# A change to a kernel

A Trainium2 kernel in raw Bass. Each change is traced through the code before it is run; then its result is given, and at the end why.

## The inputs

From the reference program:

~~~python
kernel_name = 'mk_cond_resid_d2_seqx_r4_2a4fdc'
~~~

The reference program's inputs, by name, type and shape:

~~~text
x: float32 [2, 1024, 256]
itok_B_0_2: int32 [2]
itok_B_0_15: int32 [2]
L0_cond_expert_wi: float32 [4, 256, 1024]
L0_cond_expert_wo: float32 [4, 1024, 256]
L0_cond_share_wi: float32 [3, 256, 1024]
L0_cond_share_wo: float32 [3, 1024, 256]
L0_cond_gate_vecs: float32 [3, 4]
L0_cond_gate_w1: float32 [1024, 256]
L0_cond_gate_w2: float32 [256, 4]
L1_cond_fc1_w: float32 [1024, 256]
L1_cond_fc1_b: float32 [1024]
L1_cond_fc2_w: float32 [192, 1024]
L1_cond_fc2_b: float32 [192]
L1_cond_experts_w: float32 [16, 64, 1024]
L1_cond_experts_b: float32 [16, 64]
~~~

## The kernel

This version passes the check below. Parts that the changes do not touch are left out, as marked.

~~~python
import concourse.bass as bass
from concourse import mybir
from contextlib import ExitStack
def residual_moe_program(nc, x, itok_gate, itok_part, expert_wi, expert_wo, share_wi, share_wo, gate_vecs,
                         gate_w1, gate_w2, fc1_w, fc1_b, fc2_w, fc2_b, experts_w, experts_b, out):
    f32 = mybir.dt.float32
    f32r = mybir.dt.float32r
    i32 = mybir.dt.int32
    ALU = mybir.AluOpType
    ACT = mybir.ActivationFunctionType
    AX = mybir.AxisListType
    P = 128
    B, S, D = x.shape
    F = share_wi.shape[2]
    SHARED = fc2_w.shape[0]
    NSH = share_wi.shape[0]
    NE = expert_wi.shape[0]
    NPART = experts_w.shape[0]
    T = 512
    TB = S // T
    DK = D // P
    NF = F // P
    J = NF // 2
    SHARPNESS = 10.0
    REST = SHARED - P
    Q = 32
    NQ = P // Q
    DJ, SJ = D // Q, SHARED // Q
    PASSES = [(0, 0, "share", 0), (0, 1, "share", 0), (1, 0, "share", 1), (1, 1, "share", 1),
              (2, 0, "first", None), (3, 0, "second", None), (4, 0, "share", 2), (4, 1, "share", 2),
              (5, 1, "first", None), (6, 1, "second", None), (7, 0, "last", None), (7, 1, "last", None)]
    NP = len(PASSES)
    NS = J * NP
    FIRST_PASS = [0, 2, 4, 5, 6, 8, 9, 10]
    NSETS = len(FIRST_PASS)
    L1_SET = NSETS - 1
# ... lines 37 to 46 left out
    BLOCK = {"11": (1, 0), "12": (1, 1), "21": (0, 0), "22": (0, 1)}
    USED = ["11", "21", "22", "12"]
    SUMS = ["U2", "U3", "22", "21", "12"]
    RING = 5
# ... lines 51 to 57 left out
    HOME = {"11": 0, "22": 0, "21": 1, "12": 2}
# ... lines 59 to 64 left out
    def made_count(s, blk):
        return 4 * s + made_of(s).index(blk) + 1
    def used_count(s, blk):
        return 4 * s + USED.index(blk) + 1
    def ring(s, blk):
        return (made_count(s, blk) - 1) % RING
    def set_count(m, j):
        return J * m + 1 + (j if m else [1, 2, 3, 0].index(j))
# ... lines 73 to 75 left out
    with ctx:
        def sb(name, shape, dt=f32):
            return ctx.enter_context(nc.sbuf_tensor(name, shape, dt))
        def sem(name):
            return ctx.enter_context(nc.semaphore(name))
        stage_up = sb("stage_up", [P, J, 8, P])
# ... lines 82 to 84 left out
        wd_hi = sb("wd_hi", [P, NF, D], f32r)
        wd_lo = sb("wd_lo", [P, NF, D], f32r)
# ... lines 87 to 89 left out
        hid_hi = sb("hid_hi", [P, RING, T], f32r)
        hid_lo = sb("hid_lo", [P, RING, T], f32r)
# ... lines 92 to 94 left out
        mix = sb("mix", [P, B * TB, DK, T])
        spill = sb("spill", [P, 2 * DK, T])
        back = sb("back", [P, 4, T])
        home = sb("home", [P, 4, T])
# ... lines 99 to 103 left out
        gate_part = sb("gate_part", [P, B, D])
# ... lines 105 to 108 left out
        b2 = sb("b2", [P, B, DK])
# ... lines 110 to 121 left out
        gate = sb("gate", [P, B, 4])
        table = sb("table", [P, 1])
        held = nc.dram_tensor("held_share", [NSH, B, TB, P, DK * T], f32, kind="Internal").ap()
# ... lines 125 to 135 stand in the diff
        MIX_ORDER = [[0, 1, 2, 3], [0, 2, 3, 1]]
        one = [back[:, i, :] for i in range(4)]
        two = [spill[:, i, :] for i in range(4)]
        MIX_HOME = [[one, one, two, one],
                    [two, [half(0, 0), half(0, 1), half(1, 0), half(1, 1)], one, [home[:, i, :] for i in range(4)]]]
        T_HOME = [one, one, [x_raw[:, :]] + one[:3], two]
        def x_home(q):
            if q == 1:
                return tuple(spill[:, i, :] for i in range(4))
            return tuple(mix[:, TB * X_BATCH[q] + t, k, :] for t in range(TB) for k in range(DK))
        def x_of(q, op):
            b11, b21, _, b22 = x_home(q)
# ... lines 148 to 150 left out
            return 4 * (q - 2) + MIX_ORDER[q - 2].index(block) + 1
        def bank(name):
            return ctx.enter_context(nc.psum_tensor(name, [P, T], f32))
# ... lines 154 to 161 stand in the diff
        dn_loaded = [sem(f"dn_loaded{j}") for j in range(J)]
        raw_in = [sem(f"raw_in{i}") for i in range(2)]
        turned = sem("turned")
# ... lines 165 to 169 left out
        bias_loaded = sem("bias_loaded")
        out_stored = sem("out_stored")
        held_out = [sem(f"held_out{t}") for t in range(TB)]
# ... lines 173 to 189 left out
        wu_ready = sem("wu_ready")
# ... lines 191 to 199 left out
        hid_ready = sem("hid_ready")
        down_done = sem("down_done")
        out_taken = [sem(f"out_taken{t}") for t in range(TB)]
# ... lines 203 to 210 left out
        gate_exp_done = sem("gate_exp_done")
        third_done = sem("third_done")
        part_done = sem("part_done")
# ... lines 214 to 228 stand in the diff
        UP_SPLIT = {J * (FIRST_PASS[m] - 1) + 1 + j: (m, j) for m in range(1, NSETS) for j in range(J)}
        DN_SPLIT = {J * (FIRST_PASS[m] - 1) + 2 + j: (m, j) for m in range(1, NSETS) for j in range(J)}
        UP_SPLIT.update({0: (0, 2), 1: (0, 3), 2: (0, 0)})
# ... lines 232 to 236 left out
        KEEP_AT = [11, 14, 17, 20, 22]
        LATE_22 = [41, 44]
        MIX = {29: 0, 31: 1, 33: 2, 35: 3}
# ... lines 240 to 250 stand in the diff
            def load_pair(j, wi, wo):
                cols = slice(2 * j * P, (2 * j + 2) * P)
                for k in range(DK):
                    sp.dma_start(stage_up[:, j, 2 * k:2 * k + 2, :],
                                 wi[k * P:(k + 1) * P, cols].rearrange("p (f c) -> p f c", c=P))\
                        .then_inc(up_loaded[j], 16)
            def load_pair_down(j, wi, wo):
                cols = slice(2 * j * P, (2 * j + 2) * P)
                sp.dma_start(stage_dn[:, 2 * j:2 * j + 2, :], wo[cols, :].rearrange("(f p) d -> p f d", p=P))\
                    .then_inc(dn_loaded[j], 16)
            x_rows = x.rearrange("b (n p) d -> p (b n) d", p=P)
            for t in range(TB):
# ... lines 263 to 273 left out
            def load_x(t):
                src = x[1, t * T:(t + 1) * T, :].rearrange("(j i) (k q c) -> i j k q c", i=Q, k=DK, q=NQ)
                for k in range(DK):
                    for q in range(NQ):
                        dst = mix[q * Q:(q + 1) * Q, TB + t, k, :].rearrange("i (j c) -> i j c", c=Q)
                        sp.dma_start(dst, src[:, :, k, q, :]).then_inc(x_blocks[t], 16)
# ... lines 280 to 289 left out
            col = lambda v: v.rearrange("(p a) -> p a", a=1)
            with nc.allow_non_contiguous_dma(reason="biases, one element a partition"):
                sp.dma_start(b1[:, :], fc1_b.rearrange("(f p) -> p f", p=P)).then_inc(bias_loaded, 16)
                for b in range(B):
# ... lines 294 to 297 left out
                    sp.dma_start(b2[:, b, 0:1], col(fc2_b[0:P])).then_inc(bias_loaded, 16)
                    sp.dma_start(b2[0:REST, b, 1:2], col(fc2_b[P:SHARED])).then_inc(bias_loaded, 16)
                    sp.dma_start(b2[REST:P, b, 1:2], experts_b[bass.ds(e_idx[b], 1), :].rearrange("a p -> p a"))\
                        .then_inc(bias_loaded, 16)
            def expert(e, b):
                at = bass.ds(t_idx[b] + e, 1)
                return (expert_wi[at, :, :].rearrange("a d f -> (a d) f"),
                        expert_wo[at, :, :].rearrange("a f d -> (a f) d"))
            def source(m):
                p = FIRST_PASS[m]
                _, b, kind, i = PASSES[p]
# ... lines 309 to 311 left out
            def load_raw(j):
# ... lines 313 to 320 left out
                for q in range(NQ):
                    part = slice(q * Q, (q + 1) * Q)
                    if j == J:
                        src = experts_w[bass.ds(e_idx[1], 1), :, :]\
# ... lines 325 to 331 left out
                    for f in range(2):
                        cols = slice((2 * j + f) * P + q * Q, (2 * j + f) * P + (q + 1) * Q)
                        sp.dma_start(dn[part, f, 0:SJ, :], fc2_w[:, cols].rearrange("(d i) c -> i d c", i=Q))\
                            .then_inc(raw_in[1], 16)
                        sp.dma_start(dn[part, f, SJ:DJ, :], experts_w[bass.ds(e_idx[0], 1), :, cols]
                                     .rearrange("a (d i) c -> i (a d) c", i=Q)).then_inc(raw_in[1], 16)
            def keep_turned(j):
                sp.wait_ge(turned, 2 * j + (2 if j < J else 1))
                if j < J:
                    sp.dma_start(held_up[j], back[:, 2, :]).then_inc(turned_out[0], 16)
                    sp.dma_start(held_dn[j], back[:, 3, :]).then_inc(turned_out[1], 16)
                else:
                    sp.dma_start(held_rows, back[:, 3, :]).then_inc(turned_out[1], 16)
# ... lines 345 to 353 left out
            def load_rows():
                sp.wait_ge(wd_ready, dn_count(L1_SET, 0))
                sp.dma_start(rows_v, held_rows.rearrange("p (f c) -> p f c", f=NF)).then_inc(rows_in, 16)
            def keep_x(b):
                sp.wait_ge(x_back if b else raw_kept, 4)
                src = spill[:, :, :] if b else mix[:, 0:TB, :, :].rearrange("p t k n -> p (t k) n")
                sp.dma_start(held_x[b].rearrange("n p t -> p n t"), src).then_inc(x_out[b], 16)
            def load_back(b, o):
# ... lines 362 to 372 left out
                elif b == 0:
                    sp.wait_ge(mix_step, 1 if o == 1 else 2)
                elif o == 0:
                    sp.wait_ge(mix_step, 3)
                elif o == 1:
                    sp.wait_ge(wu_ready, set_count(L1_SET, 1))
                elif o == 2:
                    sp.wait_ge(x_ready_pool[2], len(LOW_POOL[2]))
                    sp.wait_ge(x_ready[2], len(LOW_DVE[2]))
                for i in [2, 3, 0, 1]:
                    src = held[i, b, t, :, k * T:(k + 1) * T] if i < NSH else held_x[b, block]
                    sp.dma_start(MIX_HOME[b][o][i], src).then_inc(held_in[4 * b + o], 16)
            def hold(p, t):
                _, b, _, i = PASSES[p]
                sp.wait_ge(out_taken[t], evacuated(t, p))
                sp.dma_start(held[i, b, t], spill[:, DK * t:DK * (t + 1), :].rearrange("p k n -> p (k n)"))\
                    .then_inc(held_out[t], 16)
            def store_blocks(n):
                t, k = divmod(n, DK)
                dst = out[0, t * T:(t + 1) * T, :].rearrange("(j i) (k q c) -> i j k q c", i=Q, k=DK, q=NQ)
                sp.wait_ge(y_back, n + 1)
# ... lines 394 to 415 stand in the diff
                    hold(p - 1, 1)
                if it == 1:
                    keep_x(0)
                    keep_x(1)
                    sp.wait_ge(wu_ready, set_count(0, 1))
# ... lines 421 to 423 left out
                if it - 1 in UP_SPLIT and UP_SPLIT[it - 1][0] < L1_SET:
                    m, n = UP_SPLIT[it - 1]
                    sp.wait_ge(wu_ready, set_count(m, n))
                    if m + 1 < L1_SET:
# ... lines 428 to 430 left out
                if it - 1 in DN_SPLIT and DN_SPLIT[it - 1][0] < L1_SET:
                    m, n = DN_SPLIT[it - 1]
                    sp.wait_ge(wd_ready, dn_count(m, n))
                    if m + 1 < L1_SET:
# ... lines 435 to 455 left out
                    load_back(1, 2)
                if it == 40:
# ... lines 458 to 477 stand in the diff
                a21, a11, a22, a12, s1, s2, s3, s4 = (stage_up[:, j, i, :] for i in range(8))
                before = 4 * (set_count(m, j) - 1)
                pool.wait_ge(up_loaded[j], 32 * (m + 1))
                pool.tensor_tensor(s1, a21, a22, ALU.add).then_inc(w_sums, 1)
# ... lines 482 to 486 left out
            def up_low(m, j):
                pool.wait_ge(wu_hi_done, set_count(m, j))
                pool.tensor_tensor(wu_lo[:, j, :, :], stage_up[:, j, 1:8, :], wu_hi[:, j, :, :].bitcast(f32),
                                   ALU.subtract).then_inc(wu_ready, 1)
            def down_low(m, j):
                fs = slice(2 * j, 2 * j + 2)
                pool.wait_ge(wd_hi_done, dn_count(m, j))
                pool.tensor_tensor(wd_lo[:, fs, :], stage_dn[:, fs, :], wd_hi[:, fs, :].bitcast(f32),
                                   ALU.subtract).then_inc(wd_ready, 1)
            def rows_low(j):
                fs = slice(2 * j, 2 * j + 2)
                pool.wait_ge(rows_hi_done, j + 1)
                pool.tensor_tensor(wd_lo[:, fs, SHARED:D], rows_v[:, fs, :], wd_hi[:, fs, SHARED:D].bitcast(f32),
                                   ALU.subtract).then_inc(rows_ready, 1)
            def x_sum(q, op):
# ... lines 502 to 505 left out
                elif op == X_T1:
                    pool.wait_ge(mix_step, max(mixed(q, 0), mixed(q, 2)))
                elif op == X_T4:
                    pool.wait_ge(mix_step, mixed(q, 1))
                else:
                    pool.wait_ge(mix_step, max(mixed(q, 2), mixed(q, 3)))
                    if q == 2:
                        pool.wait_ge(mix_step, 4)
                if op in (X_T2, X_T4):
                    pool.wait_ge(t_made[q], 1 if op == X_T2 else 2)
                dst, a, b = {X_T1: (t1, b12, b11), X_T2: (t2, b22, t1), X_T3: (t3, b22, b12), X_T4: (t4, b21, t2)}[op]
                pool.tensor_tensor(dst, a, b, ALU.subtract).then_inc(t_made[q], 1)
# ... lines 518 to 521 left out
            def mixture(b, o):
                _, _, third, whole = MIX_HOME[b][o]
                pool.wait_ge(third_done, 4 * b + o + 1)
                pool.tensor_tensor(third, third, whole, ALU.add).then_inc(part_done, 1)
# ... lines 526 to 590 left out
        def _(pe):
            def product(ps, hi_w, lo_w, hi_m, lo_m, start, stop):
                pe.matmul(ps, hi_w, hi_m, start=start, stop=False, skip_group_check=True)
                pe.matmul(ps, hi_w, lo_m, start=False, stop=False, skip_group_check=True)
                return pe.matmul(ps, lo_w, hi_m, start=False, stop=stop, skip_group_check=True)
# ... lines 596 to 600 left out
            def turn_x(t, h):
                pe.wait_ge(x_loaded[2 * t + h], 16)
                for k in range(DK):
                    for j in range(2 * h, 2 * h + 2):
                        mm = pe.transpose(out_ps[t][k][:, j * P:(j + 1) * P], nat_x[:, t, j, k * P:(k + 1) * P],
                                          ident[:, :])
                    if h:
                        mm.then_inc(x_turned, 1)
            def first(t):
# ... lines 610 to 627 left out
                for k in range(DK):
                    b, op = x_at[k]
                    pe.wait_ge(first_x, 2 * t + k + 1)
                    for blk, ps in zip(blocks, banks):
                        mm = pe.matmul(ps[:, :], wu_hi[:, J - 1, 2 * k + BLOCK[blk][0], :], x_lo[:, b, op, :],
                                       start=False, stop=k == DK - 1, skip_group_check=True)
                        if k == DK - 1:
                            mm.then_inc(up_done, 1)
            def up(s, name):
                if s >= NS:
                    return
                p, j = divmod(s, J)
                m, b, _, _ = PASSES[p]
                w, op, n, start, stop = PRODUCTS[name]
                if name == "P1":
                    if p == FIRST_PASS[m] or p == 1 and j == 0:
                        pe.wait_ge(wu_ready, set_count(m, j))
                    pe.wait_ge(hid_ready, made_count(s - 1, "22" if s > 1 else "11"))
                if name == "P6":
                    pe.wait_ge(hid_ready, made_count(s - 1, "21"))
                if name == "P5":
                    pe.wait_ge(hid_ready, made_count(s - 1, "12" if s > 1 else "22"))
# ... lines 650 to 655 left out
                if name == "P3":
                    pe.wait_ge(sum_done, sum_count(s, "22"))
                if s in X_STEP:
# ... lines 659 to 693 stand in the diff
                        if p == FIRST_PASS[m]:
                            pe.wait_ge(wd_ready, dn_count(m, j))
                        if p == NP - 1:
                            pe.wait_ge(rows_ready, j + 1)
                    pe.wait_ge(hid_ready, made_count(s, blk))
                    if j == 0 and p and blk in ("11", "22"):
                        pe.wait_ge(out_taken[t], evacuated(t, p - 1))
                if s == 0 and blk in ("11", "22"):
# ... lines 702 to 718 stand in the diff
                down(0, "11", 1)
                down(0, "21", 0)
                down(0, "21", 1)
                up(1, "P1")
                up(1, "P6")
                down(0, "22", 0)
                up(1, "P2")
                up(1, "P7")
                down(0, "22", 1)
                up(1, "P5")
                down(0, "12", 0)
# ... lines 730 to 735 stand in the diff
                down(it, "11", 1)
                up(it + 1, "P6")
                down(it, "21", 0)
                down(it, "21", 1)
                up(it + 1, "P2")
                down(it, "22", 0)
                up(it + 1, "P7")
                up(it + 1, "P5")
                down(it, "22", 1)
                up(it + 1, "P4")
                down(it, "12", 0)
                up(it + 1, "P3")
                down(it, "12", 1)
            def gate_first(b):
# ... lines 750 to 752 left out
                for half in range(DK):
                    mm = pe.matmul(aux_ps[:, half * P:(half + 1) * P], gate_part[:, b, half * P:(half + 1) * P],
                                   ones[:, :], start=True, stop=True)
                mm.then_inc(gate_up, 1)
            def gate_second(b):
# ... lines 758 to 760 left out
                for half in range(DK):
                    mm = pe.matmul(aux_ps[:, 0:4], gate_hid[:, half, :], gw2[:, half, :],
                                   start=(half == 0), stop=(half == DK - 1))
                mm.then_inc(gate_logits, 1)
            def warm(n):
                for _ in range(n):
# ... lines 767 to 775 left out
            for it in range(NS):
                if it == 0:
                    first_operands()
# ... lines 779 to 784 stand in the diff
                    up(it + 1, "P1")
                else:
                    up(it + 1, "P1")
                    if it == 40:
                        gate_second(1)
                    down(it, "11", 0)
                up(it + 1, "P6")
                down(it, "11", 1)
                up(it + 1, "P2")
                down(it, "21", 0)
# ... lines 795 to 797 left out
                down(it, "21", 1)
                up(it + 1, "P5")
                down(it, "22", 0)
# ... lines 801 to 803 left out
                down(it, "22", 1)
                up(it + 1, "P3")
                down(it, "12", 0)
# ... lines 807 to 810 left out
        def _(act):
# ... lines 812 to 816 left out
            def high(s, blk):
                c, _ = BLOCK[blk]
                f = 2 * (s % J) + c
                if s == 0:
                    act.wait_ge(up_done, up_count(0, blk))
                    src = [up_ps[0], up_ps[1], up_ps[2], aux_ps][USED.index(blk)][:, :]
                else:
# ... lines 824 to 827 left out
                    src = up_ps[HOME[blk]][:, :]
                if s >= L1_STEP:
                    g = s - L1_STEP
                    if g == 0 and blk == "11":
                        act.wait_ge(bias_loaded, 16 * (1 + 3 * B))
                    act.activation(src, src, ACT.Gelu, bias=b1[:, f:f + 1]).then_inc(gelu_done, 1)
                    act.wait_ge(gelu_done, 4 * g + made_of(s).index(blk) + 1)
                n = made_count(s, blk) - 1 - RING
                if n >= 0:
                    act.wait_ge(down_done, used_count(n // 4, made_of(n // 4)[n % 4]))
                dst = hid_hi[:, ring(s, blk), :]
                if s < L1_STEP:
                    act.activation(dst, src, ACT.Relu).then_inc(hi_done, 1)
# ... lines 841 to 849 left out
            def down_high(m, j):
                fs = slice(2 * j, 2 * j + 2)
                act.wait_ge(dn_loaded[j], 16 * (m + 1))
                if m:
                    act.wait_ge(down_done, used_count(J * (FIRST_PASS[m] - 1) + j, "12"))
                act.copy(wd_hi[:, fs, :], stage_dn[:, fs, :]).then_inc(wd_hi_done, 1)
            def rows_high(j):
# ... lines 857 to 859 left out
                act.wait_ge(down_done, used_count(J * L1_PASS + j, "12"))
                act.copy(wd_hi[:, fs, SHARED:D], rows_v[:, fs, :]).then_inc(rows_hi_done, 1)
            def x_highs(q, *ops):
                for op in ops:
# ... lines 864 to 868 left out
                    else:
                        act.wait_ge(mix_step, mixed(q, {X_B11: 0, X_B21: 1, X_B22: 3}[op]))
                    act.copy(x_hi[:, X_BATCH[q], op, :], x_of(q, op)).then_inc(xhi_done[q], 1)
            def third(b, o):
                act.wait_ge(gate_step, GATE_STEPS * (b + 1))
                at = MIX_HOME[b][o][2]
                act.wait_ge(held_in[4 * b + o], 16 * 4)
                act.activation(at, at, ACT.Copy, scale=gate[:, b, 3:4]).then_inc(third_done, 1)
            def scaled(o):
                t, k = divmod(MIX_ORDER[1][o], DK)
                if o:
                    act.wait_ge(mix_step, 4 + o)
                else:
                    act.wait_ge(gate_step, GATE_STEPS * B)
                act.wait_ge(out_taken[t], evacuated(t, GATE_PASSES[1][-1]))
                act.activation(aux_ps[:, :], mix[:, TB + t, k, :], ACT.Copy, scale=gate[:, 1, 0:1])\
                    .then_inc(scaled_done, 1)
            def take_out(p, t):
                _, b, kind, i = PASSES[p]
                s = J * p + J - 1
                act.wait_ge(down_done, used_count(s, "21" if t == 0 else "12"))
                if kind == "share":
# ... lines 891 to 899 left out
                    for k in range(DK):
                        op = act.copy(spill[:, DK * t + k, :], out_ps[t][k][:, :])
                else:
# ... lines 903 to 905 left out
                        act.wait_ge(x_out[0], 16)
                    for k in range(DK):
# ... lines 908 to 919 stand in the diff
                    .then_inc(gate_exp_done, 1)
            def gate_relu(b):
                act.wait_ge(gate_up, b + 1)
                act.activation(gate_hid[:, :, :].rearrange("p k n -> p (k n)"), aux_ps[:, 0:DK * P], ACT.Relu)\
                    .then_inc(gate_hid_done, 1)
            def first_high(n):
# ... lines 926 to 928 left out
                act.copy(x_hi[:, b, op, :], out_ps[t][k][:, :]).then_inc(first_x_hi, 1)
            def keep_raw(n):
# ... lines 931 to 935 left out
                act.copy(mix[:, t, k, :], out_ps[t][k][:, :]).then_inc(raw_kept, 1)
# ... lines 937 to 939 left out
            w0 = stage_up[:, 0, 0:4, :].rearrange("p s c -> p (s c)")
# ... lines 941 to 957 left out
            for it in range(NS):
# ... lines 959 to 982 left out
                if it == 4:
                    act.wait_ge(pair_step, 2 * B)
                    for b in range(B):
                        act.activation(pair_exp[:, b, :], gv[:, b, :], ACT.Exp, scale=SHARPNESS,
                                       bias=pair_bias[:, b:b + 1]).then_inc(pair_exp_done, 1)
# ... lines 988 to 1013 left out
                    take_out(p, 0)
                if s < NS:
# ... lines 1016 to 1024 stand in the diff
                    x_highs(1, X_T3, X_T4, X_B22)
                if it == 28:
# ... lines 1027 to 1038 left out
                    third(1, 1)
                if it == 41:
                    scaled(2)
# ... lines 1042 to 1051 stand in the diff
                if name == "U2":
                    dve.wait_ge(p1_saved, s)
                    dve.wait_ge(up_done, up_count(s, "P6"))
                    if s > 1:
                        dve.wait_ge(sum_done, sum_count(s - 1, "12"))
                    out_, ps, other = u2, up_ps[1], p1_copy
                elif name == "U3":
                    dve.wait_ge(up_done, up_count(s, "P7"))
                    dve.wait_ge(sum_done, sum_count(s, "U2"))
                    out_, ps, other = u3, up_ps[1], u2
                elif name == "22":
                    dve.wait_ge(up_done, up_count(s, "P5"))
                    dve.wait_ge(sum_done, sum_count(s, "U3"))
                    dve.wait_ge(hid_ready, made_count(s, "11"))
                    out_, ps, other = up_ps[0], up_ps[2], u3
                elif name == "21":
                    dve.wait_ge(up_done, up_count(s, "P4"))
                    out_, ps, other = up_ps[1], up_ps[1], u2
                else:
                    dve.wait_ge(up_done, up_count(s, "P3"))
                    out_, ps, other = up_ps[2], up_ps[2], u2
                dve.tensor_tensor(out_[:, :], ps[:, :], other[:, :], ALU.add).then_inc(sum_done, 1)
            def low(s, blk):
                dve.wait_ge(hi_done, made_count(s, blk))
                n = ring(s, blk)
                hi = hid_hi[:, n, :].bitcast(f32)
                src = up_ps[HOME[blk]] if s else [up_ps[0], up_ps[1], up_ps[2], aux_ps][USED.index(blk)]
                if s < L1_STEP:
                    dve.scalar_tensor_tensor(out=hid_lo[:, n, :], in0=src[:, :], scalar=0.0, in1=hi, op0=ALU.max,
                                             op1=ALU.subtract).then_inc(hid_ready, 1)
                else:
                    dve.tensor_tensor(hid_lo[:, n, :], src[:, :], hi, ALU.subtract).then_inc(hid_ready, 1)
            def take_out(p, t):
                _, b, kind, _ = PASSES[p]
                s = J * p + J - 1
                dve.wait_ge(down_done, used_count(s, "21" if t == 0 else "12"))
                if kind == "last" and b == 0 and t == 0:
                    dve.wait_ge(bias_loaded, 16 * (1 + 3 * B))
                for k in range(DK):
                    dst = mix[:, TB * b + t, k, :]
                    if kind == "second":
                        if k == 0:
                            dve.wait_ge(out_taken[t], evacuated(t, p - 1))
                        op = dve.scalar_tensor_tensor(out=dst, in0=out_ps[t][k][:, :], scalar=pair_w[:, b, 1:2],
                                                      in1=dst, op0=ALU.mult, op1=ALU.add)
                    else:
# ... lines 1098 to 1123 stand in the diff
                    dve.tensor_reduce(pair_max[:, b:b + 1], gv[:, b, 0:4], AX.X, ALU.max).then_inc(pair_step, 1)
                dve.wait_ge(pair_step, B)
                dve.tensor_scalar(pair_bias[:, :], pair_max[:, :], -SHARPNESS, None, ALU.mult).then_inc(pair_step, B)
            def pair_weight_steps():
                dve.wait_ge(pair_exp_done, B)
                for b in range(B):
                    dve.tensor_reduce(pair_sum[:, b:b + 1], pair_exp[:, b, 0:4], AX.X, ALU.add)\
# ... lines 1131 to 1137 left out
            def token():
                p = GATE_PASSES[1][-1]
                b = PASSES[p][1]
                dve.wait_ge(down_done, used_count(J * p + J - 1, "21"))
                dve.wait_ge(out_taken[0], evacuated(0, p - 1))
                for k in range(DK):
                    dve.scalar_tensor_tensor(out=gate_token[:, k:k + 1], in0=out_ps[0][k][:, 0:1],
                                             scalar=pair_w[:, b, 1:2], in1=mix[:, TB * b, k, 0:1], op0=ALU.mult,
                                             op1=ALU.add).then_inc(token_done, 1)
            def gate_terms(p):
                _, b, kind, i = PASSES[p]
# ... lines 1149 to 1151 left out
                else:
                    dve.wait_ge(out_taken[0], evacuated(0, p))
                if p == 0:
                    dve.wait_ge(gw_loaded, 32)
                for k in range(DK):
                    count = DK * GATE_PASSES[b].index(p) + k
                    if kind == "share":
                        n, col = DK * (1 + i) + k, spill[:, k, 0:1]
                    elif last:
                        n, col = k, gate_token[:, k:k + 1]
                    else:
                        n, col = k, mix[:, TB * b, k, 0:1]
                    part = gate_part[:, b, :]
# ... lines 1165 to 1171 left out
            def gate_maximum(b):
                dve.wait_ge(gate_logits, b + 1)
                dve.tensor_reduce(gate_max[:, b:b + 1], aux_ps[:, 0:4], AX.X, ALU.max).then_inc(gate_step, 1)
# ... lines 1175 to 1185 left out
            def mixture(b, o, *steps):
                t, k = divmod(MIX_ORDER[b][o], DK)
                at = mix[:, TB * b + t, k, :]
                s0, s1, s2, _ = MIX_HOME[b][o]
# ... lines 1190 to 1229 left out
            def first_sum(op):
                t1, t2, t3, t4 = T_HOME[0]
                if op == X_T1:
                    dve.wait_ge(raw_kept, 3)
                    dst, a, b = t1, mix[:, 1, 0, :], mix[:, 0, 0, :]
                elif op == X_T2:
                    dve.wait_ge(t_made[0], 1)
                    dst, a, b = t2, out_ps[1][1][:, :], t1
                elif op == X_T3:
                    dst, a, b = t3, out_ps[1][1][:, :], mix[:, 1, 0, :]
                else:
                    dve.wait_ge(t_made[0], 2)
                    dst, a, b = t4, mix[:, 0, 1, :], t2
# ... lines 1243 to 1255 left out
            def turn(j):
# ... lines 1257 to 1259 left out
                if j < J:
                    dve.wait_ge(raw_in[0], 16 * NQ * DK * (j + 1))
                    dve.transpose(back[:, 2, :], back[:, 0, :]).then_inc(turned, 1)
                    dve.wait_ge(raw_in[1], 16 * NQ * 4 * (j + 1))
                else:
                    dve.wait_ge(raw_in[1], 16 * NQ * (4 * J + DJ - SJ))
                dve.transpose(back[:, 3, :], back[:, 1, :]).then_inc(turned, 1)
            dve.wait_ge(up_loaded[0], 32)
            dve.tensor_copy(wu_hi[:, J - 1, 0:4, :], stage_up[:, 0, 0:4, :]).then_inc(first_hi, 1)
# ... lines 1269 to 1284 left out
            for it in range(NS):
# ... lines 1286 to 1291 left out
                if s < NS:
# ... lines 1293 to 1311 left out
                if it == 43:
                    take_out(10, 0)
                if it == 41:
# ... lines 1315 to 1323 stand in the diff
                if s < NS:
                    total(s, "U3")
                    if it == 0 or s >= L1_STEP:
# ... lines 1327 to 1339 left out
                    mixture(1, 3, 1)
                if s < NS:
                    total(s, "21")
# ... lines 1343 to 1349 stand in the diff
                    total(s, "12")
                if it == 28:
                    gate_maximum(0)
                if s < NS:
# ... lines 1354 to 1375 left out
                    x_lows(3, X_T3)
                if it in TURN_AT:
                    turn(TURN_AT.index(it))
# ... lines 1379 to 1388 stand in the diff
def kernel(**inputs):
    import numpy as _np
    import concourse.bacc as _bacc
# ... lines 1392 to 1395 left out
    for name in _INS:
        a = _np.ascontiguousarray(inputs[name])
        arrays[f"in_{name}_dram"] = a
        args.append(nc.dram_tensor(f"in_{name}_dram", a.shape, _mybir.dt.from_np(a.dtype), kind="ExternalInput").ap())
    x = inputs['x']
    args.append(nc.dram_tensor("out_0_dram", x.shape, _mybir.dt.float32, kind="ExternalOutput").ap())
# ... lines 1402 to 1404 left out
~~~

## The check

Each version is built for the chip and then run in the instruction-level simulator with its race detector on. The run must end, and the outputs must be finite and agree with the reference within bounds. A version can fail by a data race, a semaphore race, a deadlock, NaN or inf, wrong values, a read of memory that it has not written, or a refusal by the build. The simulator fills memory that was never written with NaN and refuses most reads of bytes that still belong to an earlier tile.

## Change 1, to the kernel above

~~~diff
--- before.py
+++ after.py
@@ -125,11 +125,8 @@
         held_x = nc.dram_tensor("held_x", [B, TB * DK, P, T], f32, kind="Internal").ap()
         held_up = nc.dram_tensor("held_up", [J, P, 4 * P], f32, kind="Internal").ap()
         held_dn = nc.dram_tensor("held_dn", [J, P, 2 * D], f32, kind="Internal").ap()
-        held_x1 = nc.dram_tensor("held_x1", [T, D], f32, kind="Internal").ap()
         held_rows = nc.dram_tensor("held_rows", [P, NF * (D - SHARED)], f32, kind="Internal").ap()
         nat_x = mix[:, :, :, :].rearrange("p t k n -> p t (k n)").rearrange("p t (j d) -> p t j d", d=D)
-        out_rows = out.rearrange("b (n p) d -> p (b n) d", p=P)
-        nat_y = stage_up[:, :, :, :].rearrange("p j s c -> p j (s c)").rearrange("p t (j d) -> p t j d", d=D)
         rows_v = stage_dn[:, 0:2, :].rearrange("p f d -> p (f d)").rearrange("p (f c) -> p f c", f=NF)
         def half(j, i):
             return stage_up[:, j, 4 * i:4 * i + 4, :].rearrange("p s c -> p (s c)")
@@ -154,8 +151,9 @@
         up_ps = [bank(f"up_ps{i}") for i in range(3)]
         out_ps = [[bank(f"out_ps{t}{k}") for k in range(DK)] for t in range(TB)]
         aux_ps = bank("aux_ps")
-        ROWS_PS = [(out_ps[1][0], 0), (out_ps[1][0], D), (out_ps[1][1], 0), (aux_ps, 0)]
-        LAST_ROWS = [(0, 2), (2, 1), (3, 1)]
+        LAST = [(0, 0, 0, T), (0, 1, 0, T), (1, 0, 0, T), (1, 1, 0, T // 2), (1, 1, T // 2, T)]
+        def last_parts(t, k):
+            return [(aux_ps if c0 else out_ps[t][k], c0, c1) for u, h, c0, c1 in LAST if (u, h) == (t, k)]
         x_loaded = [sem(f"x_loaded{t}") for t in range(2 * TB)]
         x_blocks = [sem(f"x_blocks{t}") for t in range(TB)]
         up_loaded = [sem(f"up_loaded{j}") for j in range(J)]
@@ -214,15 +212,9 @@
         scaled_done = sem("scaled_done")
         mix_part = sem("mix_part")
         mix_step = sem("mix_step")
-        biased = sem("biased")
-        x1_turned = sem("x1_turned")
-        x1_out = sem("x1_out")
-        x1_in = sem("x1_in")
         y_back = sem("y_back")
         x1_added = sem("x1_added")
         last_done = sem("last_done")
-        rows_done = sem("rows_done")
-        y_done = sem("y_done")
         GATE_STEPS = 5
         GATE_TERMS = (1 + NSH) * DK
         GATE_PASSES = [[0, 2, 5, 6], [1, 3, 7, 9]]
@@ -240,11 +232,12 @@
         block = ctx.enter_context(nc.Block())
         def evacuated(t, p):
             return p + 1
-        def store_last(engine, k):
-            dst = out[1, 0:T, :].rearrange("(j i) (k q c) -> i j k q c", i=Q, k=DK, q=NQ)
-            engine.wait_ge(y_back, 4 + k + 1)
-            for q in range(NQ):
-                src = home[q * Q:(q + 1) * Q, k, :].rearrange("i (j c) -> i j c", c=Q)
+        def store_last(engine, n, *parts):
+            t, k, c0, c1 = LAST[n]
+            dst = out[1, t * T + c0:t * T + c1, :].rearrange("(j i) (k q c) -> i j k q c", i=Q, k=DK, q=NQ)
+            engine.wait_ge(y_back, 4 + n + 1)
+            for q in parts:
+                src = home[q * Q:(q + 1) * Q, DK * t + k, c0:c1].rearrange("i (j c) -> i j c", c=Q)
                 engine.dma_start(dst[:, :, k, q, :], src).then_inc(out_stored, 16)
         @block.sync
         def _(sp):
@@ -394,22 +387,6 @@
                 for q in range(NQ):
                     src = half(t, k)[q * Q:(q + 1) * Q, :].rearrange("i (j c) -> i j c", c=Q)
                     sp.dma_start(dst[:, :, k, q, :], src).then_inc(out_stored, 16)
-            def turn_x1(k):
-                dst = held_x1.rearrange("(j i) (k q c) -> i j k q c", i=Q, k=DK, q=NQ)
-                sp.wait_ge(x1_turned, k + 1)
-                for q in range(NQ):
-                    src = back[q * Q:(q + 1) * Q, k, :].rearrange("i (j c) -> i j c", c=Q)
-                    sp.dma_start(dst[:, :, k, q, :], src).then_inc(x1_out, 16)
-            def load_x1():
-                sp.wait_ge(x1_out, 16 * NQ * DK)
-                sp.wait_ge(wu_ready, set_count(L1_SET, J - 1))
-                sp.dma_start(nat_y[:, TB + 1, :, :], held_x1.rearrange("(j p) d -> p j d", p=P)).then_inc(x1_in, 16)
-            def store_rows(i):
-                c, n = LAST_ROWS[i]
-                tile = TB + 1
-                sp.wait_ge(y_done, i + 1)
-                sp.dma_start(out_rows[:, 4 * tile + c:4 * tile + c + n, :], nat_y[:, tile, c:c + n, :])\
-                    .then_inc(out_stored, 16)
             for it in range(NS):
                 p, j = divmod(it, J)
                 if j == 0 and p and PASSES[p - 1][2] == "share":
@@ -458,20 +435,16 @@
                     load_rows()
                 if j == J - 1 and PASSES[p][2] == "share":
                     hold(p, 0)
-                if it == 45:
-                    turn_x1(0)
-                    turn_x1(1)
                 if it == 46:
                     store_blocks(0)
                     store_blocks(1)
-                    load_x1()
                 if it == 47:
                     store_blocks(2)
                     store_blocks(3)
-            store_last(sp, 0)
-            for i in range(len(LAST_ROWS) - 1):
-                store_rows(i)
-            sp.wait_ge(out_stored, 16 * (6 * NQ + len(LAST_ROWS)))
+            store_last(sp, 0, 0, 1, 2, 3)
+            for n in range(2, len(LAST)):
+                store_last(sp, n, 0, 1)
+            sp.wait_ge(out_stored, 16 * (4 + len(LAST)) * NQ)
         @block.gpsimd
         def _(pool):
             def weight_sums(m, j):
@@ -659,35 +632,10 @@
                     wait_x(X_STEP.index(s), op)
                 product(up_ps[n][:, :], wu_hi[:, j, w, :], wu_lo[:, j, w, :], x_hi[:, b, op, :], x_lo[:, b, op, :],
                         start, stop).then_inc(up_done, 1)
-            def down_rows(s, blk, h):
-                j = s - J * (NP - 1)
-                c, _ = BLOCK[blk]
-                f = 2 * j + c
-                if h == 0:
-                    pe.wait_ge(hid_ready, made_count(s, blk))
-                    if j == 0 and blk == "22":
-                        pe.wait_ge(out_taken[1], evacuated(1, NP - 2))
-                n = ring(s, blk)
-                for i in (2 * h, 2 * h + 1):
-                    ps, at = ROWS_PS[i]
-                    ps = ps[:, at:at + D]
-                    cols = slice(i * P, (i + 1) * P)
-                    pe.matmul(ps, hid_hi[:, n, cols], wd_hi[:, f, :], start=j == 0 and blk == "22" and at == 0,
-                              stop=False, skip_group_check=True)
-                    pe.matmul(ps, hid_hi[:, n, cols], wd_lo[:, f, :], start=False, stop=False, skip_group_check=True)
-                    mm = pe.matmul(ps, hid_lo[:, n, cols], wd_hi[:, f, :], start=False,
-                                   stop=j == J - 1 and blk == "12", skip_group_check=True)
-                    if j == J - 1 and blk == "12":
-                        mm.then_inc(rows_done, 1)
-                if j < J - 1 and h:
-                    mm.then_inc(down_done, 1)
             def down(s, blk, k):
                 p, j = divmod(s, J)
                 m = PASSES[p][0]
                 c, t = BLOCK[blk]
-                if p == NP - 1 and t == 1:
-                    down_rows(s, blk, k)
-                    return
                 f = 2 * j + c
                 if k == 0:
                     if blk == "11":
@@ -702,17 +650,22 @@
                     pe.wait_ge(raw_kept, {("11", 0): 1, ("11", 1): 2, ("22", 0): 3, ("22", 1): 4}[blk, k])
                     if blk == "22":
                         pe.wait_ge(t_made[0], 3)
-                if p == NP - 1 and j == k + 1 and blk == "11":
-                    pe.wait_ge(x1_added, k + 1)
+                if p == NP - 1 and j == k + 1 and blk in ("11", "22"):
+                    pe.wait_ge(x1_added, 2 * k + t + 1 + (t == 1 and k == 1))
                 cols = slice(k * P, (k + 1) * P)
                 n = ring(s, blk)
                 start = j == 0 and blk in ("11", "22")
                 stop = j == J - 1 and blk in ("21", "12")
-                mm = product(out_ps[t][k][:, :], wd_hi[:, f, cols], wd_lo[:, f, cols], hid_hi[:, n, :],
-                             hid_lo[:, n, :], start, stop)
-                if s == NS - 1 and blk == "21":
-                    mm.then_inc(last_done, 1)
-                elif k == DK - 1:
+                if p == NP - 1:
+                    for ps, c0, c1 in last_parts(t, k):
+                        mm = product(ps[:, c0:c1], wd_hi[:, f, cols], wd_lo[:, f, cols], hid_hi[:, n, c0:c1],
+                                     hid_lo[:, n, c0:c1], start, stop)
+                        if s == NS - 1 and stop:
+                            mm.then_inc(last_done, 1)
+                else:
+                    mm = product(out_ps[t][k][:, :], wd_hi[:, f, cols], wd_lo[:, f, cols], hid_hi[:, n, :],
+                                 hid_lo[:, n, :], start, stop)
+                if k == DK - 1 and s < NS - 1:
                     mm.then_inc(down_done, 1)
             def first_operands():
                 down(0, "11", 0)
@@ -730,6 +683,14 @@
                 up(1, "P4")
                 down(0, "12", 1)
                 up(1, "P3")
+            def last_step():
+                s = NS - 1
+                for blk in ("11", "21"):
+                    down(s, blk, 0)
+                    down(s, blk, 1)
+                for k in range(DK):
+                    down(s, "22", k)
+                    down(s, "12", k)
             def last_operands(it):
                 down(it, "11", 0)
                 up(it + 1, "P1")
@@ -779,6 +740,9 @@
                     continue
                 if it == X_STEP[3] - 1:
                     last_operands(it)
+                    continue
+                if it == NS - 1:
+                    last_step()
                     continue
                 if it in LATE_22:
                     down(it, "11", 0)
@@ -908,12 +872,6 @@
                         op = act.activation(mix[:, TB * b + t, k, :], out_ps[t][k][:, :], ACT.Copy,
                                             scale=pair_w[:, b, 0:1])
                 op.then_inc(out_taken[t], 1)
-            def bias_x1(k):
-                if k == 0:
-                    act.wait_ge(mix_step, 4 * B)
-                    act.wait_ge(bias_loaded, 16 * (1 + 3 * B))
-                act.activation(home[:, 2 + k, :], mix[:, TB + 1, k, :], ACT.Identity, bias=b2[:, 1, k:k + 1])\
-                    .then_inc(biased, 1)
             def exp_of_logits(b):
                 act.wait_ge(gate_step, GATE_STEPS * b + 2)
                 act.activation(gate_exp[:, b, :], aux_ps[:, 0:4], ACT.Exp, bias=gate_bias[:, b:b + 1])\
@@ -1016,9 +974,6 @@
                     high(s, "22")
                 if s < NS:
                     high(s, "21")
-                if it == 44:
-                    bias_x1(0)
-                    bias_x1(1)
                 if it == 1:
                     x_highs(1, X_B11, X_B21)
                 if it == 2:
@@ -1042,10 +997,9 @@
                     third(1, 3)
                 if it == 42:
                     x_highs(3, X_T2, X_T3, X_B22, X_B21)
-            store_last(act, 1)
-            act.wait_ge(y_done, len(LAST_ROWS))
-            act.dma_start(out_rows[:, 4 * TB * B - 1:4 * TB * B, :], nat_y[:, TB + 1, 3:4, :])\
-                .then_inc(out_stored, 16)
+            store_last(act, 1, 0, 1, 2, 3)
+            for n in range(2, len(LAST)):
+                store_last(act, n, 2, 3)
         @block.vector
         def _(dve):
             def total(s, name):
@@ -1098,26 +1052,19 @@
                         op = dve.scalar_tensor_tensor(out=dst, in0=out_ps[t][k][:, :], scalar=b2[:, b, k:k + 1],
                                                       in1=dst, op0=ALU.add, op1=ALU.add)
                 op.then_inc(out_taken[t], 1)
-            def x1_turn(k):
-                dve.wait_ge(biased, k + 1)
-                dve.transpose(back[:, k, :], home[:, 2 + k, :]).then_inc(x1_turned, 1)
-            def add_x1(k):
-                if k == 0:
+            def add_x1(t, k):
+                if (t, k) == (0, 0):
                     dve.wait_ge(mix_step, 4 * B)
-                dve.wait_ge(down_done, used_count(J * (NP - 1) + k, "21"))
-                dve.scalar_tensor_tensor(out=out_ps[0][k][:, :], in0=out_ps[0][k][:, :], scalar=b2[:, 1, k:k + 1],
-                                         in1=mix[:, TB, k, :], op0=ALU.add, op1=ALU.add).then_inc(x1_added, 1)
-            def y_last_turn(k):
-                dve.wait_ge(last_done, k + 1)
-                dve.transpose(home[:, k, :], out_ps[0][k][:, :]).then_inc(y_back, 1)
-            def add_rows(i):
-                c, n = LAST_ROWS[i]
-                at = nat_y[:, TB + 1, c:c + n, :]
-                ps, col = ROWS_PS[c]
-                dve.wait_ge(rows_done, c + n)
-                dve.wait_ge(x1_in, 16)
-                dve.tensor_tensor(at, ps[:, col:col + n * D].rearrange("p (j d) -> p j d", d=D), at, ALU.add)\
-                    .then_inc(y_done, 1)
+                dve.wait_ge(down_done, used_count(J * (NP - 1) + k, "12" if t else "21"))
+                for ps, c0, c1 in last_parts(t, k):
+                    dve.scalar_tensor_tensor(out=ps[:, c0:c1], in0=ps[:, c0:c1], scalar=b2[:, 1, k:k + 1],
+                                             in1=mix[:, TB + t, k, c0:c1], op0=ALU.add, op1=ALU.add)\
+                        .then_inc(x1_added, 1)
+            def y_last_turn(n):
+                t, k, c0, c1 = LAST[n]
+                dve.wait_ge(last_done, n + 1)
+                ps = aux_ps if c0 else out_ps[t][k]
+                dve.transpose(home[:, DK * t + k, c0:c1], ps[:, c0:c1]).then_inc(y_back, 1)
             def pair_bias_steps():
                 dve.wait_ge(gv_loaded, 32 * B)
                 for b in range(B):
@@ -1315,9 +1262,8 @@
                     mixture(1, 1, 1, 2)
                 if it == 42:
                     mixture(1, 2, 3)
-                if it == 45:
-                    x1_turn(0)
-                    x1_turn(1)
+                if it in (45, 46):
+                    add_x1(1, it - 45)
                 if it == 46:
                     y_back_turn(2)
                     y_back_turn(3)
@@ -1343,7 +1289,7 @@
                 if s < NS:
                     low(s, "22")
                 if it in (44, 45):
-                    add_x1(it - 44)
+                    add_x1(0, it - 44)
                 if j == J - 1 and PASSES[p][2] == "second":
                     take_out(p, 0)
                 if s < NS:
@@ -1379,10 +1325,8 @@
                 if it == 45:
                     y_back_turn(0)
                     y_back_turn(1)
-            y_last_turn(0)
-            y_last_turn(1)
-            for i in range(len(LAST_ROWS)):
-                add_rows(i)
+            for n in range(len(LAST)):
+                y_last_turn(n)
 _INS = ['x', 'itok_B_0_2', 'itok_B_0_15', 'L0_cond_expert_wi', 'L0_cond_expert_wo', 'L0_cond_share_wi',
         'L0_cond_share_wo', 'L0_cond_gate_vecs', 'L0_cond_gate_w1', 'L0_cond_gate_w2', 'L1_cond_fc1_w',
         'L1_cond_fc1_b', 'L1_cond_fc2_w', 'L1_cond_fc2_b', 'L1_cond_experts_w', 'L1_cond_experts_b']
~~~

### Trace

1. The diff, in order.
- Drops `held_x1`, `out_rows` and `nat_y`.
- Replaces `ROWS_PS`/`LAST_ROWS` by `LAST` (five pieces) and `last_parts`, which puts columns 256:512 of (1,1) in `aux_ps`.
- Drops semaphores `biased`, `x1_turned`, `x1_out`, `x1_in`, `rows_done`, `y_done`.
- `store_last` takes a piece and a list of q parts. It reads `home` rows 0..3 and writes `out[1]`.
- SP loses `turn_x1`, `load_x1`, `store_rows`; its tail and the `out_stored` total change.
- PE loses `down_rows`. `down` gains new `x1_added` waits and split products, and `last_step` is added.
- ACT loses `bias_x1`; its tail gets `store_last`.
- DVE loses `x1_turn` and `add_rows`. `add_x1(t, k)` covers both halves and `y_last_turn` runs over five pieces.

2. Sizes. T=512, D=256, J=4, NP=12, NS=48, and the last pass is s=44..47. `last_parts` gives (0,0), (0,1), (1,0) one full bank each. It gives (1,1) as `out_ps[1][1]` 0:256 plus `aux_ps` 256:512. Outputs are at most 512 fp32, one bank each, so they are legal. Three `up_ps`, four `out_ps` and `aux_ps` make 8 banks, as before.

3. Does the layout of half 1 still match its store? The old form made rows (tokens on partitions); now `product` uses `wd_hi[:, f, cols]` as stationary and `hid_hi[:, n, c0:c1]` as moving, so features lie on partitions and tokens in columns. `dve.transpose` turns 32×32 blocks: home[32q+i, 32j+c] holds feature 32q+c of token 32j+i. `dst[:, :, k, q, :]` is i, j, c with token (j i), so it matches. For n=4, c0=256 gives 8 blocks, `out[1, 768:1024]`, and `home[:, 3, 256:512]`. For n=3 it is 512:768. Right.

4. Accumulation bits. At j=0, blk "22", `start` is True for each part. The Trainium skill's PSUM page says `first_mm` clears the bits of its whole bank; the two parts of (1,1) are in different banks, so neither clears the other. The columns left unwritten in each bank are never read. Later products use start=False and add onto DVE's sum because a VectorE write leaves the bits set. Closed.

5. Is `aux_ps` free at its first write in s=44? `down(44, "22", 0)` waits `out_taken[1]` ≥ 11 before `down(44, "22", 1)`. The removed `down_rows` made its first aux write at the same blk and h=1 under the same count, so the guard is no weaker. The DVE placement of the last mixture steps and of `take_out(10, 1)` is in left-out lines, and the diff does not move them.

6. `x1_added`, by hand. DVE order is it 44: `add_x1(0,0)` → 1; it 45: `add_x1(1,0)` → 2, then `add_x1(0,1)` → 3; it 46: `add_x1(1,1)`, two parts → 5. PE waits `2 * k + t + 1 + (t == 1 and k == 1)`: s=45 "11" k=0 wants 1, s=45 "22" k=0 wants 2, s=46 "11" k=1 wants 3, s=46 "22" k=1 wants 5. Every count names the right addition.

7. Could DVE and PE meet in one bank? `add_x1(1,0)` waits for `used_count(44, "12")`, which is raised by the k=1 product's last matmul. The next PE write to `out_ps[1][0]` is s=45 "22" k=0, which waits 2. `add_x1(1,1)` waits for s=45 "12", whose increment sits on the aux part, after the 0:256 part. PE's next write to either bank is s=46 "22" k=1, behind 5. The skill's TensorE page says matmuls complete in program order, so the single increment covers both parts.

8. Do the new waits form a cycle? PE at s=45 "22" needs DVE's `add_x1(1,0)`, which stands ahead of `total(46, "U3")`. That addition needs only s=44 "12", issued in PE's turn 44. The `P6` product of s=46, which U2 would need, is issued before the "22" of s=45. At turn 46, `add_x1(1,1)` needs s=45 "12", fed by hidden values DVE made a turn earlier. `add_x1(0,1)` needs s=45 "21", ahead of "22". Some DVE lines before these points are left out; nothing printed there depends on a later PE product.

9. `down_done` now stops at s=46 (`s < NS - 1`). Who waits further? The largest ring index n is for s=47's last block: n = 191 − 5 = 186, n // 4 = 46, so at most a step-46 count. `rows_high` waits on pass-10 steps and `add_x1` on 44 and 45. No printed wait is stranded, and the order 11, 21, 22, 12 holds in 44..46.

10. `last_step`: "11" k0,k1; "21" k0,k1; then "22","12" at k0 and again at k1. The hid_ready waits at k=0 cover both k. `rows_ready` ≥ 4 is met at "11". `last_done` rises at (0,0), (0,1), (1,0), (1,1) first part, (1,1) aux: 1..5, exactly `n + 1` in `LAST` order. While DVE turns n=3, PE may still write `aux_ps`, another bank. While it turns n=2, PE is on (1,1). No shared bank.

11. Bytes read by `add_x1`: `mix[:, TB + 1, k]` is the operand the old `bias_x1` read. DVE waits `mix_step` ≥ 8 in the first call and all the rest follow it. `b2` arrival is waited in DVE's `take_out(10, 0)` at it 43 (16·7). The instruction has PSUM in0, SBUF in1, and fp32 output to PSUM, with all operands starting at partition 0. Legal.

12. `home` rows 2 and 3 are new targets for `y_last_turn`. Earlier they held the operands of mixture (1,3): ACT scales row 2 and Pool adds row 3 into it and raises `part_done`. DVE finishes that mixture before `mix_step` reaches 8, which `add_x1(0,0)` waits for. The `part_done` wait inside DVE's mixture is in left-out lines. Rows 0 and 1 were overwritten this way before.

13. Stores. `y_back` is 4 from the block turns, then 5..9; `store_last` waits `4 + n + 1`. SP does n=0 with four parts, ACT n=1 with four, and for n=2..4 SP does q 0,1 and ACT q 2,3. DMAs: 16 + 4 + 4 + 12 = 36, and 16·(4+5)·4 = 576 = 16·36. The wait is for the full total, so sharing between queues does no harm. Destinations are disjoint and every (t, k, q) is stored.

14. Removed waits: ACT loses `mix_step` 8 and `bias_loaded`, but its Gelu has its own `bias_loaded` wait. SP loses `wu_ready` with `load_x1`, whose `stage_up` target is gone too. No printed line still uses a dropped name.

15. Weighing. No printed line yields a fault; counts, banks and layouts agree. The riskiest new access is DVE's update of `aux_ps` and `out_ps[1][1]` between two PE groups, closed by the s=45 "12" count on one side and `x1_added` ≥ 5 on the other. The remaining doubt is in left-out DVE lines. Forecast: passes.

Verdict before the run: it passes the check (chance of passing: 88 in 100).

### Result

The version passed the check. It also gave the right result on a Trainium2 chip.

## Why change 1 passed

A near version failed with a data race:

~~~text
PsumBankConflict: PSUM bank conflict (core 0): DVE READ(out_ps11) and the earlier PE WRITE(out_ps11) both use PSUM bank 6, partitions 0-31, and nothing orders them: the earlier instruction is PE instruction #2197 and engine DVE is only synchronized with PE instructions through #2194.
Prior Instruction I-4175 :  PE Matmult out=[dt.float32@out_ps11_set+256:[[512, 128], [1, 256]]] in=[dt.float32r@hid_hi_set+768:[[2560, 128], [1, 256]], dt.float32r@wd_lo_set+1920:[[2048, 128], [1, 128]]] start_tensor_calc=False stop_tensor_calc=True tile_size=(128, 128) tile_position=(0, 0)  update:S[last_done]++1
[cut]
~~~

From that version to this one:

~~~diff
--- before.py
+++ after.py
@@ -153,4 +153,6 @@
         aux_ps = bank("aux_ps")
         LAST = [(0, 0, 0, T), (0, 1, 0, T), (1, 0, 0, T), (1, 1, 0, T // 2), (1, 1, T // 2, T)]
+        def last_parts(t, k):
+            return [(aux_ps if c0 else out_ps[t][k], c0, c1) for u, h, c0, c1 in LAST if (u, h) == (t, k)]
         x_loaded = [sem(f"x_loaded{t}") for t in range(2 * TB)]
         x_blocks = [sem(f"x_blocks{t}") for t in range(TB)]
@@ -650,17 +652,19 @@
                         pe.wait_ge(t_made[0], 3)
                 if p == NP - 1 and j == k + 1 and blk in ("11", "22"):
-                    pe.wait_ge(x1_added, 2 * k + t + 1)
+                    pe.wait_ge(x1_added, 2 * k + t + 1 + (t == 1 and k == 1))
                 cols = slice(k * P, (k + 1) * P)
                 n = ring(s, blk)
                 start = j == 0 and blk in ("11", "22")
                 stop = j == J - 1 and blk in ("21", "12")
-                if s == NS - 1 and stop:
-                    for _, _, c0, c1 in [part for part in LAST if part[:2] == (t, k)]:
-                        product(out_ps[t][k][:, c0:c1], wd_hi[:, f, cols], wd_lo[:, f, cols], hid_hi[:, n, c0:c1],
-                                hid_lo[:, n, c0:c1], start, stop).then_inc(last_done, 1)
-                    return
-                mm = product(out_ps[t][k][:, :], wd_hi[:, f, cols], wd_lo[:, f, cols], hid_hi[:, n, :],
-                             hid_lo[:, n, :], start, stop)
-                if k == DK - 1:
+                if p == NP - 1:
+                    for ps, c0, c1 in last_parts(t, k):
+                        mm = product(ps[:, c0:c1], wd_hi[:, f, cols], wd_lo[:, f, cols], hid_hi[:, n, c0:c1],
+                                     hid_lo[:, n, c0:c1], start, stop)
+                        if s == NS - 1 and stop:
+                            mm.then_inc(last_done, 1)
+                else:
+                    mm = product(out_ps[t][k][:, :], wd_hi[:, f, cols], wd_lo[:, f, cols], hid_hi[:, n, :],
+                                 hid_lo[:, n, :], start, stop)
+                if k == DK - 1 and s < NS - 1:
                     mm.then_inc(down_done, 1)
             def first_operands():
@@ -1053,10 +1057,13 @@
                     dve.wait_ge(mix_step, 4 * B)
                 dve.wait_ge(down_done, used_count(J * (NP - 1) + k, "12" if t else "21"))
-                dve.scalar_tensor_tensor(out=out_ps[t][k][:, :], in0=out_ps[t][k][:, :], scalar=b2[:, 1, k:k + 1],
-                                         in1=mix[:, TB + t, k, :], op0=ALU.add, op1=ALU.add).then_inc(x1_added, 1)
+                for ps, c0, c1 in last_parts(t, k):
+                    dve.scalar_tensor_tensor(out=ps[:, c0:c1], in0=ps[:, c0:c1], scalar=b2[:, 1, k:k + 1],
+                                             in1=mix[:, TB + t, k, c0:c1], op0=ALU.add, op1=ALU.add)\
+                        .then_inc(x1_added, 1)
             def y_last_turn(n):
                 t, k, c0, c1 = LAST[n]
                 dve.wait_ge(last_done, n + 1)
-                dve.transpose(home[:, DK * t + k, c0:c1], out_ps[t][k][:, c0:c1]).then_inc(y_back, 1)
+                ps = aux_ps if c0 else out_ps[t][k]
+                dve.transpose(home[:, DK * t + k, c0:c1], ps[:, c0:c1]).then_inc(y_back, 1)
             def pair_bias_steps():
                 dve.wait_ge(gv_loaded, 32 * B)
~~~

The place where it could most easily have broken is the last output block, (1,1), which is turned in two column pieces so that DVE can start on columns 0:256 while PE still computes 256:512. The skill's PSUM page forbids two engines in one bank and quadrant at once, even at disjoint columns. `last_parts` keeps this right: `(aux_ps if c0 else out_ps[t][k], c0, c1)` puts the second piece in another bank, and `y_last_turn` follows with `ps = aux_ps if c0 else out_ps[t][k]`.

The near version wrote both pieces to `out_ps[t][k][:, c0:c1]`, each with its own `last_done` increment. DVE's turn of n=3 waits `last_done` ≥ 4, which the first piece raises. The message names a PE matmul into `out_ps11_set+256`, PE instruction #2197, while DVE is synchronized only through #2194: the three matmuls of the second piece lie beyond that wait. The reported conflict is a DVE read against that write, in bank 6.

The split runs through all of pass 11, so the sums stay whole: `add_x1` updates both parts, and PE waits `x1_added` ≥ 5 before step 46's "22" at k=1. The rule is the skill page's; the message reports a breach of it.

The trace in hindsight. The forecast was right. Step 10 decided it: turning n=3 while PE writes `aux_ps` is "another bank", exactly what the near version lacked. Steps 6 and 7 recount correctly: 1, 2, 3, 5, with waits 1, 2, 3, 5. Steps 9 and 13 also recount: 186 // 4 = 46 and 36 DMAs, 576.

Step 4's "add onto DVE's sum" rests on the bits staying set, which the skill page supports. 

Steps 5, 8 and 12 rested on left-out lines: the final use of `aux_ps` before step 44, the DVE order, and the `part_done` wait. The passing run settles these doubts for the simulator's check; the chip run gave the right result.

To carry over. When an output block is split by columns so that VectorE can read one piece while TensorE writes the next, check that the pieces lie in different PSUM banks (or quadrants), and that every earlier product, addition and wait count of that block follows the split.
